# A change to a kernel

A Trainium2 kernel in raw Bass. Each change is traced through the code before it is run; then its result is given, and at the end why.

## The inputs

From the reference program:

~~~python
kernel_name = 'mk_xattn_ffn_d2_seqx_r8_3e7f0e'
~~~

The reference program's inputs, by name, type and shape:

~~~text
x: float32 [16, 128, 256]
ctx_2048: float32 [16, 128, 256]
L0_xattn_ssm_kernel: float32 [16, 256]
L0_xattn_D: float32 [16]
L0_ffn_gate_weight: float32 [16, 256]
L0_ffn_e_score_correction_bias: float32 [16]
L0_ffn_gate_w: float32 [16, 128, 256]
L0_ffn_up_w: float32 [16, 128, 256]
L0_ffn_down_w: float32 [16, 256, 128]
L0_ffn_sh_gate_w: float32 [256, 256]
L0_ffn_sh_up_w: float32 [256, 256]
L0_ffn_sh_down_w: float32 [256, 256]
L1_ffn_Wg: float32 [8, 256]
L1_ffn_W1: float32 [896, 256]
L1_ffn_W2: float32 [256, 896]
L1_ffn_W3: float32 [896, 256]
L1_ffn_A1: float32 [8, 32, 256]
L1_ffn_B1: float32 [8, 896, 32]
L1_ffn_A2: float32 [8, 32, 896]
L1_ffn_B2: float32 [8, 256, 32]
L1_ffn_A3: float32 [8, 32, 256]
L1_ffn_B3: float32 [8, 896, 32]
~~~

## The kernel

This version passes the check below. Parts that the changes do not touch are left out, as marked.

~~~python
import concourse.bass as bass
from concourse import mybir
from contextlib import ExitStack
FP32 = mybir.dt.float32
F32R = mybir.dt.float32r
BF16 = mybir.dt.bfloat16
FP16 = mybir.dt.float16
INT32 = mybir.dt.int32
ALU = mybir.AluOpType
ACT = mybir.ActivationFunctionType
AX = mybir.AxisListType
P = 128
BATCH = 16
SEQ = 128
DIM = 256
TOKENS = BATCH * SEQ
TILES = TOKENS // P
HALVES = DIM // P
# ... lines 19 to 27 left out
EXPERTS = 16
GROUPS = 4
TOP_GROUPS = 2
TOP_EXPERTS = 4
# ... lines 32 to 34 left out
MOE_COLS = 3 * DIM
# ... lines 36 to 39 left out
STAGES, LATE_STAGES = 4, 2
# ... lines 41 to 43 left out
ROUTED_TILES = 2 * ROUTED_PAIRS
ROW = DIM + EXPERTS
ROW_SLOTS, Y_SLOTS = 8, 4
# ... lines 47 to 54 left out
PICKS = 2
LORA_BLOCKS = 7
LORA_CHUNKS = LORA_BLOCKS + 1
LORA_COLS = 6 * DIM
def build(nc, a, out):
    x_rows = a["x"].rearrange("(t p) d -> p t d", p=P)
    out_rows = out.rearrange("(t p) d -> p t d", p=P)
    kpad_dram = nc.dram_tensor("kpad_scratch", [HEADS, KPAD], FP32).ap()
    y_dram = nc.dram_tensor("y_scratch", [TOKENS, ROW], FP32).ap()
    slots_dram = nc.dram_tensor("slots_scratch", [ROUTED_TILES * P, DIM], FP32).ap()
    with ExitStack() as whole:
        banks = [whole.enter_context(nc.psum_tensor(f"bank{i}", [P, 512], FP32)) for i in range(8)]
        def far(name, shape, dt=F32R):
            return whole.enter_context(nc.sbuf_tensor(name, shape, dt, side="right"))
        with ExitStack() as residual:
            def keep(name, shape, dt=FP32):
                return residual.enter_context(nc.sbuf_tensor(name, shape, dt))
            ident = keep("ident", [P, P])
            norm = (keep("stats", [P, TILES, 6]), keep("meanvar", [P, TILES, 2]), keep("rstd", [P, TILES]),
                    keep("minus_half", [P, TILES]))
            x_sb = keep("x_sb", [P, TILES, DIM])
            bias_sb, comb_idx = keep("bias_sb", [P, EXPERTS]), keep("comb_idx", [P, TILES, TOP_EXPERTS], INT32)
            with ExitStack() as layer:
                def parts(name, shape):
                    return [layer.enter_context(nc.sbuf_tensor(name + part, shape, F32R)) for part in ("_hi", "_lo")]
                w = parts("moe_w", [P, FBLOCKS, MOE_COLS])
                with ExitStack() as queries:
                    q_t = queries.enter_context(nc.sbuf_tensor("q_t", [P, HALVES, TOKENS], FP32, side="right"))
                    with ExitStack() as memory:
                        conv_phase(nc, memory, a, x_rows, kpad_dram, ident, x_sb, norm, q_t, *w, banks)
                    with ExitStack() as memory:
                        x_parts = [memory.enter_context(nc.sbuf_tensor(name, [P, HALVES, TOKENS], F32R))
                                   for name in ("moe_x_hi", "moe_x_lo")]
                        conv_end_phase(nc, memory, a, y_dram, ident, x_sb, bias_sb, norm, q_t, *x_parts, banks)
# ... lines 89 to 95 stand in the diff
    stats, meanvar, rstd, minus_half = norm
    def sb(name, shape, dt=FP32):
        return memory.enter_context(nc.sbuf_tensor(name, shape, dt))
    ctx_t = sb("ctx_t", [P, HALVES, TOKENS])
    toeplitz = sb("toeplitz", [P, HEADS, 2 * P])
    y = sb("y", [P, 4, DIM])
    kv = sb("kv", [P, 2, HALVES, PAIRS])
    prod = sb("prod", [P, 2, PAIRS])
    kpad = sb("kpad", [HEADS, KPAD])
    d_col = sb("d_col", [HEADS, 1])
    stage = sb("stage", [P, STAGES, MOE_COLS])
    QUARTERS = 4
    TOEPLITZ_PARTS = ((0, 2), (2, HEADS // 2), (HEADS // 2, HEADS))
    with ExitStack() as s:
        def sem(name):
            return s.enter_context(nc.semaphore(name))
        kpad_zero, k_loaded, d_added, kpad_stored = map(sem, ("kpad_zero", "k_loaded", "d_added", "kpad_stored"))
        toeplitz_loaded = [sem(f"toeplitz_loaded{i}") for i in range(len(TOEPLITZ_PARTS))]
        x_loaded = [sem(f"x_loaded{i}") for i in range(QUARTERS)]
        ctx_loaded, ident_done = map(sem, ("ctx_loaded", "ident_done"))
        stats_done, mv_done, rstd_step = map(sem, ("stats_done", "mv_done", "rstd_step"))
        y_ready, q_transposed, q_copied = map(sem, ("y_ready", "q_transposed", "q_copied"))
        kv_ready, conv_done, prod_ready, reduced = map(sem, ("kv_ready", "conv_done", "prod_ready", "reduced"))
        hi_split, lo_split = sem("hi_split"), sem("lo_split")
        staged = [sem(f"staged{i}") for i in range(STAGES)]
        q_banks, conv_banks = banks[4:8], banks[0:4]
# ... lines 122 to 124 left out
        def _(sp):
            for i in range(QUARTERS):
                sp.dma_start(x_sb[:, 4 * i:4 * i + 4, :], x_rows[:, 4 * i:4 * i + 4, :]).then_inc(x_loaded[i], 16)
            def load_toeplitz(part):
                first, end = TOEPLITZ_PARTS[part]
                sp.dma_start(toeplitz[:, first:end, :], bass.AP(kpad_dram.tensor, first * KPAD, [
                    [1, P], [KPAD, end - first], [1, 2 * P]])).then_inc(toeplitz_loaded[part], 16)
            sp.wait_ge(kpad_stored, 16)
            load_toeplitz(0)
            for h in range(HALVES):
                sp.dma_start(ctx_t[:, h, :], a["ctx_t"][h]).then_inc(ctx_loaded, 16)
            for part in range(1, len(TOEPLITZ_PARTS)):
                load_toeplitz(part)
            for k, n in enumerate(W_ORDER[:SPLIT_EARLY]):
                if k >= STAGES:
                    sp.wait_ge(lo_split, k - STAGES + 1)
                sp.dma_start(stage[:, k % STAGES, :], a["moe_weights"][n]).then_inc(staged[k % STAGES], 16)
        @block.gpsimd
        def _(pool):
            nc.gpsimd.memset(kpad[:, :], 0.0).then_inc(kpad_zero, 1)
            nc.gpsimd.memset(ident[:, :], 0.0).then_inc(ident_done, 1)
            nc.gpsimd.memset(minus_half[:, :], -0.5)
            pool.wait_ge(ident_done, 1)
            nc.gpsimd.affine_select(out=ident[:, :], in_=ident[:, :], compare_op=ALU.not_equal, fill=1.0,
                                    base=0, pattern=[[-1, P]], channel_multiplier=1).then_inc(ident_done, 1)
# ... lines 150 to 158 left out
            for h in range(HEADS):
                if h % 2:
                    k, n = h // 2, W_ORDER[h // 2]
                    pool.wait_ge(hi_split, k + 1)
                    nc.gpsimd.tensor_tensor(w_lo[:, n, :], stage[:, k % STAGES, :], w_hi[:, n, :].bitcast(FP32),
                                            ALU.subtract).then_inc(lo_split, 1)
# ... lines 165 to 174 left out
        def _(act):
# ... lines 176 to 184 left out
            for k, n in enumerate(W_ORDER[:SPLIT_EARLY]):
                act.wait_ge(staged[k % STAGES], 16 * (k // STAGES + 1))
                nc.scalar.copy(w_hi[:, n, :], stage[:, k % STAGES, :]).then_inc(hi_split, 1)
# ... lines 188 to 214 left out
        def _(dve):
            dve.wait_ge(k_loaded, 32)
            nc.vector.tensor_tensor(kpad[:, P - 1:P], kpad[:, P - 1:P], d_col[:, :], ALU.add).then_inc(d_added, 1)
            for i in range(QUARTERS + 1):
                if i < QUARTERS:
                    dve.wait_ge(x_loaded[i], 16)
                    for t in range(4 * i, 4 * i + 4):
                        nc.vector.bn_stats(stats[:, t, :], x_sb[:, t, :]).then_inc(stats_done, 1)
# ... lines 223 to 236 left out
            for n in range(HEADS * CHUNKS):
# ... lines 238 to 241 left out
                for m in range(HALVES):
                    if n >= 1:
                        dve.wait_ge(reduced, HALVES * (n - 1) + m + 1)
                    nc.vector.tensor_tensor(
                        prod[:, m, :].rearrange("p (b j i) -> p b j i", j=HEAD_DIM, i=HEAD_DIM),
                        conv_banks[2 * c + m][:, :].rearrange("p (b j i) -> p b j i", j=HEAD_DIM, i=HEAD_DIM),
                        query[m].unsqueeze(2).broadcast_to(wide), ALU.mult).then_inc(prod_ready, 1)
# ... lines 249 to 255 left out
def conv_end_phase(nc, memory, a, y_dram, ident, x_sb, bias_sb, norm, q_t, x_hi, x_lo, banks):
    stats, meanvar, rstd, minus_half = norm
    def sb(name, shape, dt=FP32):
        return memory.enter_context(nc.sbuf_tensor(name, shape, dt))
# ... lines 260 to 264 left out
    with ExitStack() as s:
        def sem(name):
            return s.enter_context(nc.semaphore(name))
        att_turned, x_added, stats_done, mv_done, rstd_step, gate_loaded = map(sem, (
            "att_turned", "x_added", "stats_done", "mv_done", "rstd_step", "gate_loaded"))
        y_ready, turned, xt_copied, hi_done, lo_done, logits_done = map(
            sem, ("y_ready", "turned", "xt_copied", "hi_done", "lo_done", "logits_done"))
        y_stored = sem("y_stored")
        block = s.enter_context(nc.Block())
        @block.sync
        def _(sp):
            sp.dma_start(gate_sb[:, :, :], a["moe_gate"]).then_inc(gate_loaded, 16)
            sp.dma_start(bias_sb[:, :], a["moe_bias"].partition_broadcast(P)).then_inc(gate_loaded, 16)
            for n in range(PAIRS_T):
                sp.wait_ge(y_ready, n + 1)
                sp.dma_start(y_dram.rearrange("(t p) d -> p t d", p=P)[:, 2 * n:2 * n + 2, 0:DIM],
                             y[:, 2 * n:2 * n + 2, :]).then_inc(y_stored, 16)
            sp.wait_ge(y_stored, 16 * PAIRS_T)
            sp.wait_ge(gate_loaded, 32)
# ... lines 284 to 337 left out
        def _(pe):
# ... lines 339 to 348 left out
            for i in range(PAIRS_T + 2):
                if i + 2 < PAIRS_T:
                    attention_back(i + 2)
                if 1 <= i <= PAIRS_T:
# ... lines 353 to 356 left out
                    for c in range(HALVES):
                        for k in range(2):
                            last = nc.tensor.transpose(turn_banks[n % 2][:, (2 * c + k) * P:(2 * c + k + 1) * P],
                                                       y[:, 2 * n + k, c * P:(c + 1) * P], ident[:, :])
# ... lines 361 to 373 left out
def pick_first_max(dve_step, nc, values, shape, order, scratch):
# ... lines 375 to 378 left out
    dve_step(nc.vector.tensor_tensor(hit, hit, order, ALU.mult))
    dve_step(nc.vector.reduce_max(top_hit, hit, axis=AX.X))
    dve_step(nc.vector.tensor_tensor(hit, hit, top_hit_wide, ALU.is_equal))
    dve_step(nc.vector.scalar_tensor_tensor(values, hit, -BIG, values, ALU.mult, ALU.add))
    return hit
def attention_rstd(nc, norm, tiles, step, n):
    meanvar, rstd, minus_half = norm[1:]
# ... lines 386 to 390 left out
def moe_phase(nc, memory, a, y_dram, slots_dram, ident, x_sb, bias_sb, comb_idx, x_hi, x_lo, w_hi, w_lo, ctx_ring,
              banks):
    def sb(name, shape, dt=FP32):
        return memory.enter_context(nc.sbuf_tensor(name, shape, dt))
    T, E, G, PER = TILES, EXPERTS, GROUPS, EXPERTS // GROUPS
    N_PICKS, h_cols = T * TOP_EXPERTS, 2 * P
    with nc.sbuf_tensor("lane_hot", [P, N_PICKS, P], FP16) as lane_hot:
        pass
# ... lines 399 to 404 stand in the diff
    choice, rest = sb("choice", [P, T, E + SENTINELS]), sb("rest", [P, T, E + SENTINELS])
    order, best = sb("order", [P, G]), sb("best", [P, T, 8])
    pair_hi, pair_lo = sb("pair_hi", [P, T * G, 2]), sb("pair_lo", [P, T * G, 2])
    g_top, g_second, g_score, g_hit, g_mask, g_pen = (sb(n, [P, T, G]) for n in (
        "g_top", "g_second", "g_score", "g_hit", "g_mask", "g_pen"))
    top, top_hit, w_sum = (sb(n, [P, T]) for n in ("top", "top_hit", "w_sum"))
# ... lines 411 to 423 left out
    stage = rows_in[:, :, :].rearrange("p s d -> p (s d)")[:, 0:LATE_STAGES * MOE_COLS].rearrange(
# ... lines 425 to 429 left out
    gate_banks, up_banks, out_banks = banks[0:2], banks[2:4], banks[4:6]
    rank_bank, table_bank = banks[6], banks[7]
    turn_banks, gu_banks, y_banks, ht_bank = banks[0:2], banks[2:4], banks[4:6], banks[6]
    w_flat = [w[:, :, :].rearrange("p n c -> p (n c)") for w in (w_hi, w_lo)]
    with ExitStack() as s:
        def sem(name):
            return s.enter_context(nc.semaphore(name))
        order_done, sigmoid_done, step, picked_ready, weights_ready, weights_stored = map(sem, (
            "order_done", "sigmoid_done", "step", "picked_ready", "weights_ready", "weights_stored"))
        gu_done, silu_done, prod_done, hi_done, lo_done, down_done, x_added = map(sem, (
            "gu_done", "silu_done", "prod_done", "hi_done", "lo_done", "down_done", "x_added"))
        hi_split, lo_split = map(sem, ("hi_split", "lo_split"))
        staged = [sem(f"staged{i}") for i in range(LATE_STAGES)]
        ranks_done, tile_hit, hot_ready, table_done, offsets_ready, table_ready = map(sem, (
            "ranks_done", "tile_hit", "hot_ready", "table_done", "offsets_ready", "table_ready"))
        gathered = [sem(f"gathered{i}") for i in range(ROW_SLOTS // 2)]
        y_stored = [sem(f"y_stored{i}") for i in range(Y_SLOTS)]
# ... lines 447 to 452 stand in the diff
        STEPS_ROUTED = ROUTED_PAIRS + 4
        def of_pairs(q):
            return SHARED_STEPS + q
        @block.sync
        def _(sp):
            for k, n in enumerate(late):
                if k >= LATE_STAGES:
                    sp.wait_ge(hi_split, 2 * (k - LATE_STAGES) + 1)
                sp.dma_start(stage[:, k % LATE_STAGES, :], a["moe_weights"][n]).then_inc(staged[k % LATE_STAGES], 16)
            sp.wait_ge(weights_ready, 1)
            sp.dma_start(y_dram.rearrange("(t p) d -> p t d", p=P)[:, :, DIM:ROW], weights[:, :, :])\
# ... lines 464 to 469 stand in the diff
                             y_out[:, q % Y_SLOTS, :].rearrange("p (k d) -> p k d", k=2))\
                  .then_inc(y_stored[q % Y_SLOTS], 16)
# ... lines 472 to 477 stand in the diff
                n, token = EXPERTS + m % SHARED_BLOCKS, m // SHARED_BLOCKS * GROUP_T
                if m >= 2:
                    pe.wait_ge(prod_done, m - 1)
                for bank, off in ((gate_banks[m % 2], 0), (up_banks[m % 2], P)):
                    for c in range(HALVES):
                        cols = slice(c * DIM + off, c * DIM + off + P)
                        w = w_hi[:, n, cols], w_lo[:, n, cols]
                        x = x_hi[:, c, token:token + GROUP_T], x_lo[:, c, token:token + GROUP_T]
                        for k, (wp, xp) in enumerate(split_products(w, x)):
                            last = nc.tensor.matmul(bank[:, :], wp, xp, start=(c == 0 and k == 0),
                                                    stop=(c == HALVES - 1 and k == 2))
                last.then_inc(gu_done, 1)
            def shared_down(m):
# ... lines 491 to 494 left out
                for t in range(GROUP_T // P):
                    rows = slice(t * P, (t + 1) * P)
                    w = w_hi[:, n, 2 * DIM:3 * DIM], w_lo[:, n, 2 * DIM:3 * DIM]
                    for k, (ap, wp) in enumerate(split_products((act_hi[:, m % 2, rows], act_lo[:, m % 2, rows]), w)):
                        last = nc.tensor.matmul(out_banks[t // 2][:, (t % 2) * DIM:(t % 2 + 1) * DIM], ap, wp,
# ... lines 500 to 512 left out
            def slot_table():
                for n in range(N_PICKS):
                    if n % TOP_EXPERTS == 0:
                        pe.wait_ge(hot_ready, n // TOP_EXPERTS + 1)
                    last = nc.tensor.matmul(table_bank[:, 0:ROUTED_TILES], lane_hot[:, n, :], tile_hot[:, n, :],
                                            start=(n == 0), stop=(n == N_PICKS - 1))
                last.then_inc(table_done, 1)
# ... lines 520 to 536 left out
            def turn_rows(q):
                pe.wait_ge(gathered[q % (ROW_SLOTS // 2)], 32 * (2 * q // ROW_SLOTS + 1))
# ... lines 539 to 547 left out
            def gate_up(q):
                if q == 0:
                    pe.wait_ge(lo_split, 16 * len(late))
# ... lines 551 to 583 left out
            pe.wait_ge(offsets_ready, 1)
# ... lines 585 to 597 left out
        def _(act_eng):
# ... lines 599 to 609 left out
            for m in range(SHARED_STEPS):
# ... lines 611 to 613 left out
                for k in late_splits(m):
                    act_eng.wait_ge(staged[k % LATE_STAGES], 16 * (k // LATE_STAGES + 1))
                    nc.scalar.copy(w_hi[:, late[k], :], stage[:, k % LATE_STAGES, :]).then_inc(hi_split, 1)
                    act_eng.wait_ge(hi_split, 2 * k + 1)
                    nc.scalar.mul(w_lo[:, late[k], :], w_hi[:, late[k], :].bitcast(FP32), -1.0).then_inc(hi_split, 1)
# ... lines 619 to 652 left out
        def _(pool):
# ... lines 654 to 660 left out
            nc.gpsimd.affine_select(out=below[:, :], in_=below[:, :], compare_op=ALU.is_gt, fill=0.0,
                                    base=0, pattern=[[1, P]], channel_multiplier=-1)
            pool.wait_ge(order_done, 3)
            nc.gpsimd.affine_select(out=upto[:, :, :], in_=upto[:, :, :], compare_op=ALU.is_ge, fill=0.0,
                                    base=0, pattern=[[1, E], [-1, E]], channel_multiplier=0)
# ... lines 666 to 672 left out
            for m in range(SHARED_STEPS):
# ... lines 674 to 678 left out
                for k in late_splits(m):
                    pool.wait_ge(hi_split, 2 * k + 2)
                    nc.gpsimd.dma_start(w_lo[:, late[k], :], a["moe_weights"][late[k]], accum_op=ALU.add)\
                      .then_inc(lo_split, 16)
# ... lines 683 to 685 left out
            for i in range(ROUTED_TILES):
# ... lines 687 to 689 left out
                nc.gpsimd.indirect_dma_start(
                    out=rows_in[:, i % ROW_SLOTS, :], out_offset=None, in_=y_dram[:, :],
                    in_offset=bass.IndirectOffsetOnAxis(ap=slot_token[:, i:i + 1], axis=0))\
                  .then_inc(gathered[i // 2 % (ROW_SLOTS // 2)], 16)
        @block.vector
        def _(dve):
# ... lines 696 to 755 left out
            def shared_product(m):
# ... lines 757 to 759 left out
                nc.vector.tensor_tensor(act[:, m % 2, :], silu[:, m % 2, :], up_banks[m % 2][:, :],
                                        ALU.mult).then_inc(prod_done, 1)
# ... lines 762 to 812 left out
            def tile_experts():
# ... lines 814 to 816 left out
                dve.wait_ge(table_done, 1)
# ... lines 818 to 820 left out
                nc.vector.tensor_scalar_mul(w_offset[:, :], tile_expert[:, :], float(MOE_COLS))\
                  .then_inc(offsets_ready, 1)
# ... lines 823 to 857 left out
            def weight_products(q):
                dve.wait_ge(gathered[q % (ROW_SLOTS // 2)], 32 * (2 * q // ROW_SLOTS + 1))
                slot0 = 2 * q % ROW_SLOTS
                nc.vector.tensor_tensor(row_w[:, q % 2, :, :], rows_in[:, slot0:slot0 + 2, DIM:ROW],
                                        is_expert[:, 2 * q:2 * q + 2, :], ALU.mult).then_inc(w_mul, 1)
# ... lines 863 to 871 left out
            def hidden(q):
# ... lines 873 to 876 left out
                for k in range(2):
                    cols = slice(k * P, (k + 1) * P)
                    last = nc.vector.scalar_tensor_tensor(
                        h[:, q % 2, cols], sl[:, q % 2, cols], slot_w[:, q % 2, k:k + 1],
                        gu_banks[q % 2][:, k * DIM + P:(k + 1) * DIM], ALU.mult, ALU.mult)
                last.then_inc(prod_done, 1)
            for n in range(STEPS_ROUTED):
                if 3 <= n < ROUTED_PAIRS + 3:
                    hidden_low(n - 3)
                if n < ROUTED_PAIRS:
                    weight_products(n)
                    rows_low(n)
# ... lines 889 to 894 stand in the diff
    sp.dma_start(ctx_ring[:, slot, DIM:].rearrange("p (m t) -> p m t", m=HALVES),
                 a["ctx_t"].rearrange("m p t -> p m t")[:, :, b * SEQ:(b + 1) * SEQ]).then_inc(loaded, 16)
X_BANKS, OUT_BANKS, TERM_BANKS, ATT_BANKS = (0, 1), (2, 3), (4, 5), (6, 7)
SECOND, BOTH = range(2)
TG = 2
GT = TG * P
NG = TILES // TG
# ... lines 902 to 917 stand in the diff
def tail_phase(nc, memory, a, slots_dram, out_rows, ident, x_sb, comb_idx, norm, w_hi, w_lo, ctx_ring, banks):
    stats, meanvar, rstd, minus_half = norm
# ... lines 920 to 929 stand in the diff
    x_hi, x_lo = (sb(n, [P, 2, HALVES, GT], F32R) for n in ("lora_x_hi", "lora_x_lo"))
    gate_sb, order = sb("lora_gate", [P, HALVES, E]), sb("lora_order", [P, E])
    warm = sb("exp_warm", [P, 1])
    probs, hit = sb("probs", [P, TG, E]), sb("lora_hit", [P, TG, E])
    top, top_hit, prob_sum = sb("picked_top", [P, PICKS, TG]), sb("lora_top_hit", [P, TG]), sb("lora_total", [P, TG])
    masks, rw = sb("picked_masks", [P, TG, PICKS, E, RANK], BF16), sb("rw", [P, TG, PICKS])
    ident_16 = sb("ident_16", [P, P], BF16)
# ... lines 937 to 943 stand in the diff
    x_banks, out_banks, term_banks, att_banks = ([banks[b] for b in group] for group in (
        X_BANKS, OUT_BANKS, TERM_BANKS, ATT_BANKS))
    with ExitStack() as s:
        def sem(name):
            return s.enter_context(nc.semaphore(name))
        ctx_loaded = [sem(f"ctx_loaded{i}") for i in range(CTX_SLOTS)]
        staged = [sem(f"lora_staged{i}") for i in range(STAGE_SLOTS)]
        gathered = [sem(f"gathered{t}") for t in range(ROW_TILES)]
        hi_split, lo_split, gate_loaded, order_done, ident_cast, stored = map(sem, (
            "lora_hi_split", "lora_lo_split", "gate_loaded", "order_done", "ident_cast", "stored"))
        added, att_stats, att_mv, att_rstd, y_ready, scores_done, top_done, exp_done, inverse_done, scaled_done = map(
            sem, ("added", "att_stats", "att_mv", "att_rstd", "y_ready", "scores_done", "top_done", "exp_done",
                  "inverse_done", "scaled_done"))
        att_done, x_added, stats_done, mv_done, rstd_step, z_ready, turned, xt_copied, x_hi_done, x_low = map(
            sem, ("att_done", "x_added", "stats_done", "mv_done", "rstd_step", "z_ready", "turned", "xt_copied",
                  "x_hi_done", "x_low"))
        logits_done, exp_ready, probs_exp, step, picks_ready, masks_spread, rw_spread, masks_copied, rw_copied = map(
            sem, ("logits_done", "exp_ready", "probs_exp", "step", "picks_ready", "masks_spread", "rw_spread",
                  "masks_copied", "rw_copied"))
        a_done, am_mul, am_hi_done, am_lo_dve, am_lo_pool = map(sem, (
            "a_done", "am_mul", "am_hi_done", "am_lo_dve", "am_lo_pool"))
        first_done, second_done, silu_done, prod_done, weighted, both_done, hi_done, lo_done, down_done = map(sem, (
            "first_done", "second_done", "silu_done", "prod_done", "weighted", "both_done", "hi_done", "lo_done",
            "down_done"))
        terms_done = [sem("second_terms_done"), sem("both_terms_done")]
        t_mul, t_sum, t_hi_done, t_lo_done, out_done, out_added = map(sem, (
            "t_mul", "t_sum", "t_hi_done", "t_lo_done", "out_done", "out_added"))
        block = s.enter_context(nc.Block())
        def is_chunk(F):
            return 0 <= F < LAST_CHUNK
# ... lines 974 to 994 stand in the diff
                for k in low_units(S):
                    if k + STAGE_SLOTS < W_UNITS:
                        load_weights(k + STAGE_SLOTS)
                if n == 1 and attention_group(S) is not None:
                    for t in (TG * (g + 1), TG * (g + 1) + 1):
# ... lines 1000 to 1003 left out
            sp.wait_ge(stored, 16 * NG)
        @block.tensor
        def _(pe):
            def weight_cols(chunk, which, c):
                cols = slice(which * DIM + c * P, which * DIM + (c + 1) * P)
                return w_hi[:, chunk, cols], w_lo[:, chunk, cols]
            def base(F):
                g, n = F // FB, F % FB
                if n == 0:
                    pe.wait_ge(x_low, g + 1)
                if g == 0:
                    pe.wait_ge(lo_split, 2 * (n + 2))
                if F >= 2:
                    pe.wait_ge(prod_done, 2 * (F - 1))
                for w in range(2):
                    for c in range(HALVES):
                        x = x_hi[:, g % 2, c, :], x_lo[:, g % 2, c, :]
                        for k, (wp, xp) in enumerate(split_products(weight_cols(n, w, c), x)):
                            nc.tensor.matmul(x_banks[F % 2][:, w * GT:(w + 1) * GT], wp, xp,
                                             start=(w == 0 and c == 0 and k == 0), stop=False, skip_group_check=True)
            def low_rank(F, kind):
                g, n = F // FB, F % FB
                if n == 0:
                    pe.wait_ge(am_lo_pool, 2 * g + kind + 1)
                    pe.wait_ge(am_lo_dve, 2 * g + kind + 1)
                if kind == 1:
                    pe.wait_ge(prod_done, 2 * F + 1)
                for w in range(2):
                    for half in range(HALVES):
                        cols = slice(half * GT, (half + 1) * GT)
                        am = am_hi[:, kind, w, cols], am_lo[:, kind, w, cols]
                        for k, (wp, ap) in enumerate(split_products(weight_cols(n, 2 + w, half), am)):
                            last = nc.tensor.matmul(x_banks[F % 2][:, w * GT:(w + 1) * GT], wp, ap, start=False,
# ... lines 1037 to 1046 stand in the diff
                            cols = slice(w * 2 * DIM + c * DIM + half * P, w * 2 * DIM + c * DIM + (half + 1) * P)
# ... lines 1048 to 1059 stand in the diff
                    hid = hid_hi[:, F % 2, which, :], hid_lo[:, F % 2, which, :]
                    for j, (wp, hp) in enumerate(split_products(weight_cols(n, 5, half), hid)):
                        last = nc.tensor.matmul(term_banks[which][:, half * GT:(half + 1) * GT], wp, hp,
                                                start=(n == 0 and half == 0 and j == 0),
                                                stop=(n == FB - 1 and j == 2), skip_group_check=True)
                last.then_inc(terms_done[which], 1)
            def down(F):
                g, n = F // FB, F % FB
                if n == 0:
                    pe.wait_ge(rw_copied, g + 1)
                for t in range(TG):
                    rows = slice(t * P, (t + 1) * P)
                    w = w_hi[:, n, 4 * DIM:5 * DIM], w_lo[:, n, 4 * DIM:5 * DIM]
                    for k, (hp, wp) in enumerate(split_products(
                            (hid_hi[:, F % 2, BOTH, rows], hid_lo[:, F % 2, BOTH, rows]), w)):
                        last = nc.tensor.matmul(out_banks[g % 2][:, t * DIM:(t + 1) * DIM], hp, wp,
# ... lines 1076 to 1078 left out
            def low_rank_out(g):
                pe.wait_ge(t_lo_done, g + 1)
                for t in range(TG):
                    for half in range(HALVES):
                        rows = slice(t * P, (t + 1) * P)
                        cols = slice(4 * DIM + half * DIM, 4 * DIM + (half + 1) * DIM)
                        w = w_hi[:, FB, cols], w_lo[:, FB, cols]
                        for k, (hp, wp) in enumerate(split_products((t_hi[:, half, rows], t_lo[:, half, rows]), w)):
                            last = nc.tensor.matmul(out_banks[g % 2][:, t * DIM:(t + 1) * DIM], hp, wp, start=False,
                                                    stop=(half == 1 and k == 2), skip_group_check=True)
                last.then_inc(out_done, 1)
            def scores(G):
                if G >= 1:
                    pe.wait_ge(am_mul, 4 * G)
# ... lines 1093 to 1102 left out
            def attention_out(G):
                pe.wait_ge(exp_done, HALVES * TG * (G + 1))
                pe.wait_ge(scaled_done, HALVES * TG * (G + 1))
                for k in range(TG):
                    for m in range(HALVES):
                        last = nc.tensor.matmul(att_banks[0][:, k * DIM:(k + 1) * DIM], scaled[:, k, m * P:(m + 1) * P],
                                                weights[:, k, m, :], start=(m == 0), stop=(m == HALVES - 1))
                last.then_inc(att_done, 1)
            def turn(G):
                pe.wait_ge(z_ready, G + 1)
                for c in range(HALVES):
                    for k in range(TG):
                        last = nc.tensor.transpose(att_banks[1][:, c * GT + k * P:c * GT + (k + 1) * P],
                                                   z[:, k, c * P:(c + 1) * P], ident[:, :])
                last.then_inc(turned, 1)
            def logits(G):
# ... lines 1119 to 1121 left out
                for k in range(TG):
                    for c in range(HALVES):
                        last = nc.tensor.matmul(att_banks[0][:, k * E:(k + 1) * E], x_t[:, c, k * P:(k + 1) * P],
                                                gate_sb[:, c, :], start=(c == 0), stop=(c == HALVES - 1))
                last.then_inc(logits_done, 1)
            def spread_picks(G):
# ... lines 1128 to 1130 left out
                for kind in range(PICKS):
                    for half in range(HALVES):
                        for k in range(TG):
                            picked = masks[:, k, kind, half * 4:(half + 1) * 4, :].rearrange("p e r -> p (e r)")
                            cols = slice(half * GT + k * P, half * GT + (k + 1) * P)
                            last = nc.tensor.matmul(att_banks[kind][:, cols], picked, ident_16[:, :], start=True,
# ... lines 1137 to 1140 left out
                for pick in range(PICKS):
                    for k in range(TG):
                        last = nc.tensor.matmul(out_banks[G % 2][:, pick * GT + k * P:pick * GT + (k + 1) * P],
                                                rw[:, k, pick:pick + 1].broadcast_to([P, P]), ident[:, :], start=True,
                                                stop=True)
                last.then_inc(rw_spread, 1)
# ... lines 1147 to 1159 stand in the diff
                    terms(S - 2, BOTH)
                    down(S - 2)
                if n == 2 and 1 <= g <= NG:
                    low_rank_out(g - 1)
                if G is not None:
                    if n == 0:
                        scores(G)
                    if n == 1:
                        attention_out(G)
                    if n == 2:
# ... lines 1170 to 1181 stand in the diff
                act.wait_ge(second_done if k else first_done, F + 1)
                if F >= 2:
                    act.wait_ge(lo_done, 2 * (F - 1))
                nc.scalar.activation(f[:, F % 2, k, :], x_banks[F % 2][:, 0:GT], ACT.Silu).then_inc(silu_done, 1)
            def hidden_high(F):
                act.wait_ge(weighted, 2 * F + 2)
# ... lines 1188 to 1194 left out
            def inputs_high(g, u):
                kind, w = u // 2, u % 2
                act.wait_ge(am_mul, 4 * g + u + 1)
                if g >= 1:
                    act.wait_ge(second_done if kind else first_done, FB * g)
                nc.scalar.copy(am_hi[:, kind, w, :], mix[:, w, :]).then_inc(am_hi_done, 1)
            def terms_high(g):
# ... lines 1202 to 1204 left out
                nc.scalar.copy(t_hi[:, :, :], mix[:, 0, :].rearrange("p (h t) -> p h t", h=HALVES)).then_inc(t_hi_done, 1)
            def exponentials(G):
                for k in range(TG):
# ... lines 1208 to 1211 left out
                    for m in range(HALVES):
                        nc.scalar.activation(weights[:, k, m, :], att_banks[k][:, m * DIM:(m + 1) * DIM], ACT.Exp,
                                             bias=minus_top[:, b, m:m + 1],
                                             accum_out=total[:, b, m:m + 1]).then_inc(exp_done, 1)
            def turned_copies(G):
# ... lines 1217 to 1223 left out
                if G >= 2:
                    act.wait_ge(second_done, FB * (G - 1))
                nc.scalar.copy(x_hi[:, G % 2, :, :], x_t[:, :, :]).then_inc(x_hi_done, 1)
            def picks_copies(G):
                for kind in range(PICKS):
                    act.wait_ge(masks_spread, PICKS * G + kind + 1)
                    if G >= 2:
                        act.wait_ge(t_mul, 2 * (G - 1))
                    nc.scalar.copy(masks_sb[:, G % 2, kind, :], att_banks[kind][:, :]).then_inc(masks_copied, 1)
                act.wait_ge(rw_spread, G + 1)
                if G >= 2:
                    act.wait_ge(weighted, 2 * FB * (G - 1))
                nc.scalar.copy(rw_sb[:, G % 2, :, :], out_banks[G % 2][:, :].rearrange("p (k t) -> p k t", k=PICKS))\
                  .then_inc(rw_copied, 1)
            nc.scalar.activation(warm[:, :], minus_half[:, 0:1], ACT.Exp)
            for k in range(STAGE_SLOTS):
                high_weights(k)
            for S in range(FIRST_STEP, END_STEP):
                g, n = S // FB, S % FB
                G = attention_group(S)
                if G is not None:
# ... lines 1245 to 1256 left out
                if is_chunk(S - 1):
# ... lines 1258 to 1260 left out
                if n == 2 and 1 <= g <= NG:
                    terms_high(g - 1)
                if is_chunk(S):
                    silu(S, 0)
                if n == 0 and 0 <= g < NG:
                    inputs_high(g, 3)
# ... lines 1267 to 1274 stand in the diff
                for k in slots:
                    if t >= ROW_TILES and k == 0:
                        pool.wait_ge(added, 3 * (t - ROW_TILES + 1))
                    nc.gpsimd.indirect_dma_start(
                        out=rows_back[:, t % ROW_TILES, k * DIM:(k + 1) * DIM], out_offset=None, in_=slots_dram[:, :],
                        in_offset=bass.IndirectOffsetOnAxis(ap=comb_idx[:, t, k:k + 1], axis=0))\
                      .then_inc(gathered[t % ROW_TILES], 16)
            def gathers(S):
                G, n = S // FB + 2, S % FB
                if G < NG:
                    first, second = TG * G, TG * G + 1
                    for t, slots in ({0: ((first, (0, 1)),), 1: ((first, (2, 3)), (second, (0,))),
                                      2: ((second, (1,)),), 3: ((second, (2, 3)),)}).get(n, ()):
                        gather(t, slots)
            def weight(F, k):
                pool.wait_ge(prod_done, 2 * F + k + 1)
                if F % FB == 0 and k == 0:
                    pool.wait_ge(rw_copied, F // FB + 1)
                nc.gpsimd.tensor_tensor(f[:, F % 2, k, :], f[:, F % 2, k, :], rw_sb[:, F // FB % 2, k, :], ALU.mult)\
# ... lines 1294 to 1298 left out
            def inputs_low(g, u):
                kind, w = u // 2, u % 2
                pool.wait_ge(am_hi_done, 4 * g + u + 1)
                nc.gpsimd.tensor_tensor(am_lo[:, kind, w, :], mix[:, w, :], am_hi[:, kind, w, :].bitcast(FP32),
                                        ALU.subtract).then_inc(am_lo_pool, 1)
            def terms_sum(g):
                pool.wait_ge(t_mul, 2 * (g + 1))
                nc.gpsimd.tensor_tensor(mix[:, 0, :], mix[:, 0, :], mix[:, 1, :], ALU.add).then_inc(t_sum, 1)
# ... lines 1307 to 1344 left out
        def _(dve):
# ... lines 1346 to 1351 left out
            def low_weights(k):
                dve.wait_ge(hi_split, k + 1)
                cols = slice((k % 2) * W_COLS, (k % 2 + 1) * W_COLS)
                nc.vector.tensor_tensor(w_lo[:, W_CHUNK[k // 2], cols], stage[:, k % STAGE_SLOTS, :],
                                        w_hi[:, W_CHUNK[k // 2], cols].bitcast(FP32), ALU.subtract)\
                  .then_inc(lo_split, 1)
            def add_routed(t):
                rows, half = rows_back[:, t % ROW_TILES, :], 2 * DIM
                dve.wait_ge(gathered[t % ROW_TILES], 16 * TOP_EXPERTS * (t // ROW_TILES + 1))
# ... lines 1361 to 1367 left out
                nc.vector.bn_stats(stats[:, t, :], x_sb[:, t, :]).then_inc(att_stats, 1)
                dve.wait_ge(att_stats, t + 1)
                nc.vector.bn_aggr(meanvar[:, t, :], stats[:, t, :]).then_inc(att_mv, 1)
            def normalize(G):
# ... lines 1372 to 1374 left out
                for k in range(TG):
                    b = TG * G + k
                    nc.vector.tensor_scalar(y[:, k, :], x_sb[:, b, :], meanvar[:, b, 0:1], rstd[:, b:b + 1],
                                            ALU.subtract, ALU.mult).then_inc(y_ready, 1)
# ... lines 1379 to 1398 left out
            def add_attention(G):
# ... lines 1400 to 1405 left out
                for t in range(TG * G, TG * G + TG):
                    nc.vector.bn_stats(stats2[:, t, :], x_sb[:, t, :]).then_inc(stats_done, 1)
# ... lines 1408 to 1411 left out
            def router_input(G):
# ... lines 1413 to 1415 left out
                for k in range(TG):
                    t = TG * G + k
                    last = nc.vector.tensor_scalar(z[:, k, :], x_sb[:, t, :], meanvar2[:, t, 0:1], rstd2[:, t:t + 1],
                                                   ALU.subtract, ALU.mult)
                last.then_inc(z_ready, 1)
            def router_shift(G):
                logits = att_banks[0][:, 0:TG * E].rearrange("p (t e) -> p t e", e=E)
# ... lines 1423 to 1428 left out
            def router_probs(G):
# ... lines 1430 to 1432 left out
                dve_step(nc.vector.tensor_tensor(probs[:, :, :], probs[:, :, :],
                                                 prob_sum[:, :].unsqueeze(2).broadcast_to(wide), ALU.mult))
            def router_picks(G):
# ... lines 1436 to 1440 left out
                for k in range(PICKS):
# ... lines 1442 to 1450 left out
                nc.vector.tensor_tensor(rw[:, :, :].rearrange("p t k -> p k t"), top[:, :, :],
                                        prob_sum[:, :].unsqueeze(1).broadcast_to([P, PICKS, TG]), ALU.mult)\
                  .then_inc(picks_ready, 1)
            def inputs_product(g, u):
                kind, w = u // 2, u % 2
                dve.wait_ge(a_done, 2 * g + w + 1)
                if u == 2:
# ... lines 1458 to 1464 stand in the diff
                dve.wait_ge(am_hi_done, 4 * g + u + 1)
                nc.vector.tensor_tensor(am_lo[:, kind, w, :], mix[:, w, :], am_hi[:, kind, w, :].bitcast(FP32),
                                        ALU.subtract).then_inc(am_lo_dve, 1)
            def product(F, k):
                dve.wait_ge(silu_done, 2 * F + k + 1)
                nc.vector.tensor_tensor(f[:, F % 2, k, :], f[:, F % 2, k, :], x_banks[F % 2][:, GT:2 * GT], ALU.mult)\
# ... lines 1471 to 1476 left out
            def masked_terms(g):
                dve.wait_ge(am_lo_pool, 2 * min(g + 2, NG))
                dve.wait_ge(am_lo_dve, 2 * min(g + 2, NG))
                for which in (SECOND, BOTH):
                    dve.wait_ge(terms_done[which], FB * (g + 1))
                    nc.vector.tensor_tensor(mix[:, which, :], term_banks[which][:, :], masks_sb[:, g % 2, 1 - which, :],
                                            ALU.mult).then_inc(t_mul, 1)
            def terms_low(g):
                dve.wait_ge(t_hi_done, g + 1)
                nc.vector.tensor_tensor(t_lo[:, :, :], mix[:, 0, :].rearrange("p (h t) -> p h t", h=HALVES),
                                        t_hi[:, :, :].bitcast(FP32), ALU.subtract).then_inc(t_lo_done, 1)
            def add_out(g):
                tiles = slice(TG * g, TG * g + TG)
                dve.wait_ge(out_done, g + 1)
                nc.vector.tensor_tensor(x_sb[:, tiles, :], x_sb[:, tiles, :],
                                        out_banks[g % 2][:, :].rearrange("p (t d) -> p t d", t=TG), ALU.add)\
                  .then_inc(out_added, 1)
            nc.vector.tensor_copy(ident_16[:, :], ident[:, :]).then_inc(ident_cast, 1)
            for k in range(EARLY_UNITS):
# ... lines 1496 to 1498 left out
            for S in range(FIRST_STEP, END_STEP):
                g, n = S // FB, S % FB
# ... lines 1501 to 1547 left out
def lora_weights(inputs):
# ... lines 1549 to 1552 left out
    def get(n):
        return np.asarray(inputs["L1_ffn_" + n])
# ... lines 1555 to 1603 left out
~~~

## The check

Each version is built for the chip and then run in the instruction-level simulator with its race detector on. The run must end, and the outputs must be finite and agree with the reference within bounds. A version can fail by a data race, a semaphore race, a deadlock, NaN or inf, wrong values, a read of memory that it has not written, or a refusal by the build. The simulator fills memory that was never written with NaN and refuses most reads of bytes that still belong to an earlier tile.

## Change 1, to the kernel above

~~~diff
--- before.py
+++ after.py
@@ -89,7 +89,7 @@
                 ctx_ring = far("ctx_ring", [P, CTX_SLOTS, 2 * DIM], FP32)
                 with ExitStack() as memory:
                     moe_phase(nc, memory, a, y_dram, slots_dram, ident, x_sb, bias_sb, comb_idx, *x_parts, *w, ctx_ring, banks)
-            w = [far(n, [P, LORA_CHUNKS, LORA_COLS]) for n in ("lora_w_hi", "lora_w_lo")]
+            w = [keep(n, [P, LORA_CHUNKS, LORA_COLS], F32R) for n in ("lora_w_hi", "lora_w_lo")]
             with ExitStack() as memory:
                 tail_phase(nc, memory, a, slots_dram, out_rows, ident, x_sb, comb_idx, norm, *w, ctx_ring, banks)
 def conv_phase(nc, memory, a, x_rows, kpad_dram, ident, x_sb, norm, q_t, w_hi, w_lo, banks):
@@ -399,6 +399,8 @@
     ht_hi, ht_lo = (sb(n, [P, 2, h_cols], F32R) for n in ("ht_hi", "ht_lo"))
     sl, h = (sb(n, [P, 2, h_cols]) for n in ("routed_silu", "routed_h"))
     y_out = sb("y_out", [P, Y_SLOTS, 2 * DIM])
+    with nc.sbuf_tensor("lora_stage_early", [P, STAGE_SLOTS, W_COLS], FP32) as lora_stage:
+        pass
     tile_hot, reached = sb("tile_hot", [P, N_PICKS, ROUTED_TILES], FP16), sb("reached", [P, ROUTED_TILES, E])
     is_expert = sb("is_expert", [P, ROUTED_TILES, E], BF16)
     scores, weights = sb("scores", [P, T, E]), sb("router_weights", [P, T, E])
@@ -447,6 +449,7 @@
         turned, xt_low, w_mul, w_found = map(sem, ("turned", "xt_low", "w_mul", "w_found"))
         h_turned, ht_high, ht_low, y_copied, ctx_loaded = map(sem, (
             "h_turned", "ht_high", "ht_low", "y_copied", "ctx_loaded"))
+        lora_staged = sem("lora_staged_early")
         block = s.enter_context(nc.Block())
         def late_splits(m):
             return range(m * len(late) // SHARED_STEPS, (m + 1) * len(late) // SHARED_STEPS)
@@ -464,6 +467,10 @@
               .then_inc(weights_stored, 16)
             for b in range(CTX_SLOTS):
                 load_ctx(sp, a, ctx_ring, b, ctx_loaded)
+            sp.wait_ge(table_done, 1)
+            sp.wait_ge(offsets_ready, 1)
+            for k in range(STAGE_SLOTS):
+                sp.dma_start(lora_stage[:, k, :], lora_unit(a, k)).then_inc(lora_staged, 16)
             for q in range(ROUTED_PAIRS):
                 sp.wait_ge(y_copied, q + 1)
                 sp.dma_start(slots_dram.rearrange("(i p) d -> p i d", p=P)[:, 2 * q:2 * q + 2, :],
@@ -472,6 +479,7 @@
             for i in range(Y_SLOTS):
                 sp.wait_ge(y_stored[i], 16 * (ROUTED_PAIRS // Y_SLOTS))
             sp.wait_ge(ctx_loaded, 32 * CTX_SLOTS)
+            sp.wait_ge(lora_staged, 16 * STAGE_SLOTS)
         @block.tensor
         def _(pe):
             def shared_gate_up(m):
@@ -889,6 +897,8 @@
                     slot_weights(n)
                 if 1 <= n <= ROUTED_PAIRS:
                     hidden(n - 1)
+def lora_unit(a, k):
+    return a["lora_weights"][W_CHUNK[k // 2], :, (k % 2) * W_COLS:(k % 2 + 1) * W_COLS]
 def load_ctx(sp, a, ctx_ring, b, loaded):
     slot = b % CTX_SLOTS
     sp.dma_start(ctx_ring[:, slot, 0:DIM], a["ctx_keys"][b * SEQ:(b + 1) * SEQ, :]).then_inc(loaded, 16)
@@ -902,16 +912,15 @@
 FB = LORA_BLOCKS
 LAST_CHUNK = NG * FB
 FIRST_STEP, END_STEP = -FB, LAST_CHUNK + 4
+EARLY_BASE = 2
 ROW_TILES = 2
 STAGE_SLOTS, W_COLS = 4, LORA_COLS // 2
 W_UNITS = 2 * LORA_CHUNKS
 W_CHUNK = [LORA_BLOCKS] + list(range(LORA_BLOCKS))
 POOL_AM, DVE_AM = (0, 2), (1, 3)
-EARLY_UNITS = 2
+EARLY_UNITS = STAGE_SLOTS
 def low_units(S):
-    at = {FIRST_STEP + k: (EARLY_UNITS + k,) for k in range(FB + 3)}
-    at[3], at[4], at[5] = (12, 13), (14,), (15,)
-    return at.get(S, ())
+    return {-5: (4,), -4: (5,), 0: (6,), 1: (7, 8), 2: (9, 10), 3: (11, 12), 4: (13, 14), 5: (15,)}.get(S, ())
 def attention_group(S):
     group = S // FB + 1
     return group if 0 <= group < NG else None
@@ -920,10 +929,11 @@
     def sb(name, shape, dt=FP32):
         return memory.enter_context(nc.sbuf_tensor(name, shape, dt))
     T, E = TILES, LORA_EXPERTS
+    rows_back = sb("rows_back", [P, ROW_TILES, TOP_EXPERTS * DIM])
+    am_hi, am_lo = (sb(n, [P, PICKS, 2, 2 * GT], F32R) for n in ("am_hi", "am_lo"))
+    weights = sb("att_weights", [P, TG, HALVES, DIM])
     stage = sb("lora_stage", [P, STAGE_SLOTS, W_COLS])
-    rows_back = sb("rows_back", [P, ROW_TILES, TOP_EXPERTS * DIM])
     y, scaled, z = (sb(n, [P, TG, DIM]) for n in ("att_y", "att_scaled", "lora_y"))
-    weights = sb("att_weights", [P, TG, HALVES, DIM])
     minus_top, total, inverse = (sb(n, [P, T, HALVES]) for n in ("att_minus_top", "att_total", "att_inverse"))
     stats2, meanvar2, rstd2 = sb("stats2", [P, T, 6]), sb("meanvar2", [P, T, 2]), sb("rstd2", [P, T])
     x_t = sb("lora_x_t", [P, HALVES, GT])
@@ -937,7 +947,6 @@
     masks_sb = sb("masks_sb", [P, 2, PICKS, 2 * GT], BF16)
     rw_sb = sb("rw_sb", [P, 2, PICKS, GT])
     mix = sb("mix", [P, 2, 2 * GT])
-    am_hi, am_lo = (sb(n, [P, PICKS, 2, 2 * GT], F32R) for n in ("am_hi", "am_lo"))
     f = sb("hid", [P, 2, PICKS, GT])
     hid_hi, hid_lo = (sb(n, [P, 2, 2, GT], F32R) for n in ("hid_hi", "hid_lo"))
     t_hi, t_lo = (sb(n, [P, HALVES, GT], F32R) for n in ("t_hi", "t_lo"))
@@ -974,21 +983,18 @@
         @block.sync
         def _(sp):
             def load_weights(k):
-                if k >= STAGE_SLOTS:
-                    sp.wait_ge(lo_split, k - STAGE_SLOTS + 1)
-                sp.dma_start(stage[:, k % STAGE_SLOTS, :], a["lora_weights"][W_CHUNK[k // 2], :, (k % 2) * W_COLS:
-                                                                           (k % 2 + 1) * W_COLS])\
-                  .then_inc(staged[k % STAGE_SLOTS], 16)
+                sp.wait_ge(lo_split, k - STAGE_SLOTS + 1)
+                sp.dma_start(stage[:, k % STAGE_SLOTS, :], lora_unit(a, k)).then_inc(staged[k % STAGE_SLOTS], 16)
             def load_context(b):
                 sp.wait_ge(scaled_done, HALVES * (b - CTX_SLOTS + 1))
                 load_ctx(sp, a, ctx_ring, b, ctx_loaded[b % CTX_SLOTS])
             def store(g):
                 sp.wait_ge(out_added, g + 1)
                 sp.dma_start(out_rows[:, TG * g:TG * g + TG, :], x_sb[:, TG * g:TG * g + TG, :]).then_inc(stored, 16)
-            for k in range(STAGE_SLOTS):
-                load_weights(k)
             sp.dma_start(gate_sb[:, :, :], a["lora_gate"]).then_inc(gate_loaded, 16)
-            for k in range(STAGE_SLOTS, STAGE_SLOTS + EARLY_UNITS):
+            for t in range(TG):
+                sp.wait_ge(gathered[t], 16 * TOP_EXPERTS)
+            for k in range(STAGE_SLOTS, 2 * STAGE_SLOTS):
                 load_weights(k)
             for S in range(FIRST_STEP, END_STEP):
                 g, n = S // FB, S % FB
@@ -1037,10 +1043,12 @@
                                                     stop=(half == 1 and k == 2), skip_group_check=True)
                 last.then_inc(second_done if kind else first_done, 1)
             def low_rank_in(g):
-                pe.wait_ge(masks_copied, 2 * (g + 1))
+                a_banks = att_banks if g else term_banks
                 pe.wait_ge(x_low, g + 1)
                 if g == 0:
                     pe.wait_ge(lo_split, 2)
+                else:
+                    pe.wait_ge(masks_copied, 2 * (g + 1))
                 for w in range(2):
                     for half in range(HALVES):
                         for c in range(HALVES):
@@ -1048,12 +1056,14 @@
                             w_parts = w_hi[:, FB, cols], w_lo[:, FB, cols]
                             x = x_hi[:, g % 2, c, :], x_lo[:, g % 2, c, :]
                             for k, (wp, xp) in enumerate(split_products(w_parts, x)):
-                                last = nc.tensor.matmul(att_banks[w][:, half * GT:(half + 1) * GT], wp, xp,
+                                last = nc.tensor.matmul(a_banks[w][:, half * GT:(half + 1) * GT], wp, xp,
                                                         start=(c == 0 and k == 0), stop=(c == HALVES - 1 and k == 2))
                     last.then_inc(a_done, 1)
             def terms(F, which):
                 g, n = F // FB, F % FB
                 pe.wait_ge(lo_done, 2 * F + which + 1)
+                if F == 0:
+                    pe.wait_ge(am_mul, 4)
                 if n == 0 and g >= 1:
                     pe.wait_ge(t_mul, 2 * (g - 1) + which + 1)
                 for half in range(HALVES):
@@ -1147,13 +1157,13 @@
             for S in range(FIRST_STEP, END_STEP):
                 g, n = S // FB, S % FB
                 G = attention_group(S)
-                if is_chunk(S):
+                if is_chunk(S) and S >= EARLY_BASE:
                     base(S)
                 if is_chunk(S - 1):
                     low_rank(S - 1, 1)
                 if is_chunk(S):
                     low_rank(S, 0)
-                if n == 6 and G is not None:
+                if n == 6 and G is not None and G > 0:
                     low_rank_in(G)
                 if is_chunk(S - 2):
                     terms(S - 2, SECOND)
@@ -1170,12 +1180,17 @@
                         turn(G)
                     if n == 3:
                         logits(G)
+                    if n == 3 and G == 0:
+                        low_rank_in(0)
+                        for F in range(EARLY_BASE):
+                            base(F)
                     if n == 5:
                         spread_picks(G)
         @block.scalar
         def _(act):
             def high_weights(k):
-                act.wait_ge(staged[k % STAGE_SLOTS], 16 * (k // STAGE_SLOTS + 1))
+                if k >= STAGE_SLOTS:
+                    act.wait_ge(staged[k % STAGE_SLOTS], 16 * (k // STAGE_SLOTS))
                 nc.scalar.copy(w_hi[:, W_CHUNK[k // 2], (k % 2) * W_COLS:(k % 2 + 1) * W_COLS],
                                stage[:, k % STAGE_SLOTS, :]).then_inc(hi_split, 1)
             def silu(F, k):
@@ -1267,8 +1282,7 @@
                 if is_chunk(S - 1):
                     hidden_high(S - 1)
                 for k in low_units(S):
-                    if k + 2 < W_UNITS and k + 2 >= STAGE_SLOTS:
-                        high_weights(k + 2)
+                    high_weights(k)
         @block.gpsimd
         def _(pool):
             def gather(t, slots):
@@ -1458,7 +1472,9 @@
                     dve.wait_ge(am_lo_pool, 2 * g + 1)
                 if u == 3:
                     dve.wait_ge(am_lo_dve, 2 * g + 1)
-                nc.vector.tensor_tensor(mix[:, w, :], att_banks[w][:, :], masks_sb[:, g % 2, kind, :], ALU.mult)\
+                dve.wait_ge(masks_copied, PICKS * (g + 1))
+                a_bank = (att_banks if g else term_banks)[w]
+                nc.vector.tensor_tensor(mix[:, w, :], a_bank[:, :], masks_sb[:, g % 2, kind, :], ALU.mult)\
                   .then_inc(am_mul, 1)
             def inputs_low(g, u):
                 kind, w = u // 2, u % 2
~~~

### Trace

1. Hunks in order.
- `build`: `lora_w_hi/lo` move from the right side (`far`) to the left (`keep`, F32R).
- `moe_phase`: a scoped `lora_stage_early` after `y_out`, overlaid by the later tensors; semaphore `lora_staged`; four SP loads behind `table_done` and `offsets_ready`; a final wait for 64.
- `lora_unit` helper; `EARLY_BASE = 2`; `EARLY_UNITS` 2 to 4; new `low_units` table.
- `tail_phase`: `rows_back`, `am_hi/lo`, `weights` now precede `stage`.
- Tail SP: units 0..3 no longer loaded; waits on `gathered[0..1]`; then units 4..7.
- PE: `low_rank_in(0)` goes to `term_banks`, at S=-4; `base(0)`, `base(1)` there too; `terms(0, ..)` waits `am_mul` 4.
- ACT: `high_weights` has no wait for k<4, and runs unit k in the step that lists k.
- DVE: `inputs_product` waits `masks_copied` and reads `term_banks` for g=0.

2. Does `stage` in the tail lie on the bytes of `lora_stage_early`? Let R be the end of the residual tensors. Tail: weights 2·8·1536·4 = 98304; `rows_back` 2·1024·4 = 8192; `am_hi/lo` 2·(2·2·512·4) = 16384; `weights` 2·2·256·4 = 4096. So `stage` starts at R+126976.
Moe: `moe_w` takes 2·FBLOCKS·3072 = 6144·FBLOCKS. `x_parts` was entered in a `memory` that has closed, so the next left tensors start at R+6144·FBLOCKS. `ht_hi/lo` 4096, `sl,h` 4096, `y_out` 8192: 16384. Equality needs 6144·FBLOCKS = 110592, hence FBLOCKS = 18, which is 16 experts plus two shared blocks. FBLOCKS itself is in a left-out line, but 18 is a whole number and consistent with `EXPERTS + m % SHARED_BLOCKS`. Both tensors hold 4·768·4 = 12288 bytes. The addresses agree on that reading.

3. What else owns those 12288 bytes in moe? `tile_hot` is 64·RT·2 = 128·RT bytes and `reached` is 64·RT bytes, 192·RT together. Routing makes 2048·4/128 = 64 full tiles before padding, so RT is at least 64 and 192·64 = 12288. The stage therefore lies within `tile_hot` and `reached`. The stale `x_lo` handle also covers bytes there, but `shared_gate_up` must be past before `tile_hot` can be written, and `table_done` follows the matmuls that read `tile_hot`.
`table_done` sits on the last matmul; the Trainium skill's TensorE page says matmuls complete in program order, so all `tile_hot` reads are over. `reached` feeds `tile_expert`, which feeds `w_offset`, whose instruction increments `offsets_ready`. Whether some later DVE line reads `reached` again stands in left-out lines 823 to 857; nothing printed does.

4. Are the early loads complete before the tail reads them? One semaphore carries four DMAs, and `sp.wait_ge(lora_staged, 16 * STAGE_SLOTS)` asks for the full 64. The Trainium skill's DMA page warns about partial counts; the total is the only value waited for, so none can pass early. The wait precedes the block's end, and the tail's ACT reads come in the next block. Tail writes before those reads go to w, `rows_back` and others at other addresses. The bytes are written and are read at the same offsets: `[:, k, :]` in both.
Could SP now block moe? `table_done` and `offsets_ready` depend on PE and DVE work that precedes the routed pairs. SP needed nothing from them for `weights_stored`, issued earlier. The next SP duty is `y_copied`, which comes later anyway. No cycle.

5. Tail stage counts. `staged[k % 4]` now receives first k=4..7, then 8..11, 12..15. ACT waits `16 * (k // 4)`: k=4 gives 16, k=8 gives 32, k=15 gives 48. They match. SP: load 4 waits `lo_split` 1, load 7 waits 4; DVE does the four early units if the left-out body of `for k in range(EARLY_UNITS)` is `low_weights`, as before. Loop: S=-5 loads 8 (waits 5), S=-4 loads 9, S=0 10, S=1 11 and 12, S=2 13 and 14, S=3 15. All sixteen are covered, each of units 4 to 15 waiting for the preceding occupant's low split.
Does `gathered[t] >= 64` mix increments? Tile t+2's first gather waits `added`, which comes after DVE has consumed tile t's 64. Only tile t's four gathers can meet the wait.

6. PE against the weight schedule. `base(F)` for g=0 waits `2 * (n + 2)`. `base(0)`: 4. `base(1)`: 6, meaning units 0..5; units 4 and 5 are at S=-5 and S=-4. PE waits at S=-4 after `logits(0)`, so ACT and DVE have what they need from PE for that step. `base(2)` at S=2 needs 8, S=1 leaves 9; `base(3)` needs 10, S=2 leaves 11; `base(4)` 12 against 13; `base(5)` 14 against 15; `base(6)` 16, reached at S=5. No wait looks ahead of its supplier.

7. Can ACT and DVE block each other now that ACT has lost its lead? DVE `low_weights(k)` waits `hi_split` k+1, and ACT supplies it at the end of the same step, after `hidden_high(S - 1)`, which waits `weighted` 2S. At S=1 that needs POOL's `weight(0, 1)`, so DVE `product(0, 1)`. If DVE called `low_weights(7)` before that product, the step would hang; if after, it closes. The DVE loop body is left out (1501 to 1547), so the position cannot be settled. The printed lines contain no cycle, but this is the thinnest margin.

8. `low_rank_in(0)` in banks 4 and 5. Who used them before? Printed users of `term_banks` are `terms` and `masked_terms`, both later. Each `start` clears the bank's bits, but the first column half is complete by then and keeps its data. Overwrite by `terms(0, SECOND)`: it waits `am_mul` 4, which is all four g=0 products, two per bank. `terms(0, BOTH)` is behind the same wait on PE. `mix` gets its data after `a_done` w+1 as before.
Does removing the PE wait on `masks_copied` lose the ordering for `masks_sb`? `dve.wait_ge(masks_copied, PICKS * (g + 1))` supplies it: 2 for g=0, 16 for g=7. `scores(1)` writes `att_banks` after `am_mul` 4, and those products followed `masks_copied` 2, so the ACT mask reads are over.

9. `base(0)` and `base(1)` early. Banks 0 and 1 are `x_banks`; attention work uses 6, 7 and `spread_picks` uses `out_banks` (2, 3). The group opened with `start` at w=0, c=0, k=0 stays open until `low_rank(F, 0)` adds to it, and no other matmul clears those bits. `x_hi` slot 0 is rewritten only at G=2, behind `second_done` 7. `is_chunk(S) and S >= EARLY_BASE` avoids repeating either. `x_low` 1 depends on the turn at S=-5, not on later PE work.

10. Space: tail tensors are reordered and `w` changes sides, so the tail total is unchanged; the scoped stage adds nothing lasting. New operands are F32R or FP32 in SBUF or PSUM, with at most one PSUM input for DVE.

11. Weighing. The riskiest new access is the tail's unwaited `high_weights(0..3)`, closed by the address equality at R+126976 and by the wait for 64. The remaining doubt is the hidden position of `low_weights` in the DVE step (a hang), then a hidden late read of `reached`. Neither is shown by a printed line, and every printed count agrees. The forecast is a pass.

Verdict before the run: it passes the check (chance of passing: 79 in 100).

### Result

The version read memory that it had not written, or went out of bounds.

~~~text
RuntimeError: Attempt to read data for sbuf tensor lora_stage (id: 94) accessed memory that's potentially conflicting with
  - lora_stage_early (line 402, 
~~~

## Trying a fix

The message refuses a read made through `lora_stage` (id 94), the tail's tensor. Line 402 belongs to the other tensor, `lora_stage_early`, and is the scoped allocation that the change adds after `y_out`; the text is cut after that number. The early SP loads write units 0 to 3 through `lora_stage_early`. `high_weights(0)` to `high_weights(3)` then read, without a new load, through a different handle, `lora_stage`. Trace step 2 puts both at R+126976 for 12288 bytes, given FBLOCKS 18, but equal addresses do not make one tensor's bytes another's. The kernel carries data between phases by handle: `x_parts` goes to `moe_phase` after its stack has closed. A repair has to read units 0 to 3 through the tensor that wrote them. Returning that handle and using it for all of `stage` covers ACT, SP and DVE alike; the tail allocation stays to reserve the space. `w`, `x_sb`, `comb_idx` and `ctx_ring` already cross by handle.

~~~diff
--- before.py
+++ after.py
@@ -89,8 +89,9 @@
                 ctx_ring = far("ctx_ring", [P, CTX_SLOTS, 2 * DIM], FP32)
                 with ExitStack() as memory:
-                    moe_phase(nc, memory, a, y_dram, slots_dram, ident, x_sb, bias_sb, comb_idx, *x_parts, *w, ctx_ring, banks)
+                    lora_stage = moe_phase(nc, memory, a, y_dram, slots_dram, ident, x_sb, bias_sb, comb_idx, *x_parts, *w,
+                                           ctx_ring, banks)
             w = [keep(n, [P, LORA_CHUNKS, LORA_COLS], F32R) for n in ("lora_w_hi", "lora_w_lo")]
             with ExitStack() as memory:
-                tail_phase(nc, memory, a, slots_dram, out_rows, ident, x_sb, comb_idx, norm, *w, ctx_ring, banks)
+                tail_phase(nc, memory, a, slots_dram, out_rows, ident, x_sb, comb_idx, norm, *w, ctx_ring, lora_stage, banks)
 def conv_phase(nc, memory, a, x_rows, kpad_dram, ident, x_sb, norm, q_t, w_hi, w_lo, banks):
     stats, meanvar, rstd, minus_half = norm
@@ -898,4 +899,5 @@
                 if 1 <= n <= ROUTED_PAIRS:
                     hidden(n - 1)
+    return lora_stage
 def lora_unit(a, k):
     return a["lora_weights"][W_CHUNK[k // 2], :, (k % 2) * W_COLS:(k % 2 + 1) * W_COLS]
@@ -925,5 +927,5 @@
     group = S // FB + 1
     return group if 0 <= group < NG else None
-def tail_phase(nc, memory, a, slots_dram, out_rows, ident, x_sb, comb_idx, norm, w_hi, w_lo, ctx_ring, banks):
+def tail_phase(nc, memory, a, slots_dram, out_rows, ident, x_sb, comb_idx, norm, w_hi, w_lo, ctx_ring, stage, banks):
     stats, meanvar, rstd, minus_half = norm
     def sb(name, shape, dt=FP32):
@@ -933,5 +935,5 @@
     am_hi, am_lo = (sb(n, [P, PICKS, 2, 2 * GT], F32R) for n in ("am_hi", "am_lo"))
     weights = sb("att_weights", [P, TG, HALVES, DIM])
-    stage = sb("lora_stage", [P, STAGE_SLOTS, W_COLS])
+    sb("lora_stage", [P, STAGE_SLOTS, W_COLS])
     y, scaled, z = (sb(n, [P, TG, DIM]) for n in ("att_y", "att_scaled", "lora_y"))
     minus_top, total, inverse = (sb(n, [P, T, HALVES]) for n in ("att_minus_top", "att_total", "att_inverse"))
~~~

All sixteen units now pass through one handle, so the first reads name the tensor that the early loads wrote. The reservation keeps the same 12288 bytes, and no count or space total changes. If FBLOCKS or the padding differed from the trace's reading, a tail neighbour would overlap the stage and corrupt it. The other risk is a fault in the tail that this read hid, chiefly the left-out DVE order around `low_weights`. A pass is likelier. Chance of passing: 79 in 100.

The patched version passed the check.

The run confirms that reading through the writing handle is accepted; the patched version was not run on a chip. No address, byte or wait changes, so the patch quiets the check while the program does the same as before. It gives up no overlap and keeps the early loads and the new schedule. That both handles share one address still rests on the `FBLOCKS` reading, which no run tested alone.

## Why change 1 failed

The deciding rule is in the stated check: the simulator "refuses most reads of bytes that still belong to an earlier tile", and it holds for tensors laid on the same bytes too. Before the change the tail's own `load_weights(k)` for the first four units wrote `stage` under the name that was then read.

On a chip the copy would read landed bytes at the same address, given the trace's address sum, so by the code only the checker objects (not run).

The trace in hindsight. Step 4 stopped short at "The bytes are written and are read at the same offsets", which is true of the addresses. It took equal addresses as enough and did not ask under which name the bytes were written, although the check states the refusal and the diff showed the tail's early `load_weights(k)` removed. Step 11 named the right access as riskiest and closed it with the address sum and the wait, neither of which answers ownership.

The hang doubted in step 7 did not appear in the patched version, which has the same schedule. Step 2's sum, 98304 + 8192 + 16384 + 4096 = 126976, is right.

To carry over. When a change prefetches data into one SBUF tensor and a later phase reads it through a newly allocated tensor at the same address, check that the bytes were written under the reader's name, since this simulator tracks ownership by tensor and equal addresses with a completed wait do not satisfy it.
